# A change to a kernel

A Trainium2 kernel in raw Bass. Each change is traced through the code before it is run; then its result is given, and at the end why.

## The inputs

From the reference program:

~~~python
kernel_name = 'mk_adaln_d1_jaxref_r4_863b99'
~~~

The reference program's inputs, by name, type and shape:

~~~text
L0_attn_x: float32 [8, 1024, 256]
L0_attn_wq: float32 [256, 256]
L0_attn_wk_a: float32 [64, 256]
L0_attn_wk_b: float32 [256, 64]
L0_attn_wv_a: float32 [64, 256]
L0_attn_wv_b: float32 [256, 64]
L0_attn_wo: float32 [256, 256]
L0_ffn_wqkv: float32 [2, 256, 1536]
L0_ffn_q_scale: float32 [2, 64]
L0_ffn_k_scale: float32 [2, 64]
L0_ffn_wo: float32 [2, 512, 256]
L0_ffn_ln_g: float32 [2, 256]
L0_ffn_ln_b: float32 [2, 256]
L0_ffn_w1: float32 [2, 256, 1364]
L0_ffn_b1: float32 [2, 1364]
L0_ffn_w2: float32 [2, 682, 256]
L0_ffn_b2: float32 [2, 256]
L0_c: float32 [8, 256]
L0_wmod: float32 [256, 1536]
~~~

## The kernel

This version passes the check below. Parts that the changes do not touch are left out, as marked.

~~~python
from contextlib import ExitStack
import numpy as np
import concourse.bass as bass
from concourse import mybir
ALU = mybir.AluOpType
ACT = mybir.ActivationFunctionType
# ... lines 7 to 12 stand in the diff
KT = D // P
NH, HD = 16, 16
LAT = 64
DEPTH, HEADS, DH = 2, 8, 64
WIN = 128
NW = N // WIN
INNER = HEADS * DH
HID = D * 4 * 2 // 3
HB = -(-HID // P)
HL = HID - (HB - 1) * P
# ... lines 23 to 25 left out
CT = 4
CH = CT * P
NC = B * N // CH
# ... lines 29 to 33 left out
K_PARTS = (0, 0, 0, 1, 1, 2)
SROWS = len(Q_PARTS) * HD
# ... lines 36 to 41 stand in the diff
        self.sem, self.per, self.k = sem, per, 0
    def upto(self, n, c=None):
        return n * self.per + (self.per if c is None else c)
# ... lines 45 to 62 left out
    def upto(self, n):
        return n // len(self.sems) * self.per + self.per
# ... lines 65 to 70 left out
    half = np.arange(0, DH, 2, dtype=f)
# ... lines 72 to 88 left out
def build(nc, a, out):
    with ExitStack() as ctx:
# ... lines 91 to 102 left out
        with ExitStack() as first:
            w = {
                "wq": first.enter_context(nc.sbuf_tensor("wqT", [P, KT, D], F32)),
                "wa": first.enter_context(nc.sbuf_tensor("waT", [P, KT, P], F32)),
                "wkb": first.enter_context(nc.sbuf_tensor("wkbT", [P, D], F32)),
                "wvb": first.enter_context(nc.sbuf_tensor("wvbT", [P, D], F32)),
                "wo": first.enter_context(nc.sbuf_tensor("woT", [P, KT, D], F32)),
# ... lines 110 to 135 left out
def setup(nc, a, ident, identb, w, mod_d, trig_d, hi_d):
    with ExitStack() as ctx:
        def sb(name, shape, dt=F32):
            return ctx.enter_context(nc.sbuf_tensor(name, shape, dt))
        def sem(name):
            return ctx.enter_context(nc.semaphore(name))
# ... lines 142 to 158 left out
        ps = [ctx.enter_context(nc.psum_tensor(f"ps_set{i}", [P, 512], F32)) for i in range(8)]
        loaded, turned, steps, silu, stored = (sem("set_loaded"), sem("set_turned"), sem("set_steps"),
# ... lines 161 to 163 left out
        with nc.Block() as block:
# ... lines 165 to 227 left out
            def _(dve):
# ... lines 229 to 264 left out
                link(nc.vector.tensor_copy(w["wo"][:].rearrange("p k n -> p (k n)"), ps[1][:]))
                link(nc.vector.tensor_copy(w["wa"][:].rearrange("p k n -> p (k n)"), ps[2][:, 0:D]))
# ... lines 267 to 270 left out
                scale, gate = mods[:, 1:6:3, :], mods[:, 2:6:3, :]
# ... lines 272 to 294 left out
LN_INCS = 3 + RSQRT_INCS
def projections(nc, x, ident, w, mod_d, parts_d, v_d):
    with ExitStack() as ctx:
        def sb(name, shape, dt=F32):
            return ctx.enter_context(nc.sbuf_tensor(name, shape, dt))
        def sig(name, per=1):
            return Signal(ctx.enter_context(nc.semaphore("pj_" + name)), per)
# ... lines 302 to 309 left out
        hT = sb("pj_hT", [P, 2, KT, CH])
# ... lines 311 to 314 left out
        pH = ctx.enter_context(nc.psum_tensor("pj_pH", [P, KT, CH], F32))
# ... lines 316 to 319 left out
        chain = sig("chain", LN_INCS)
        normed = sig("normed")
        modded = sig("modded", 2)
        turned = sig("turned")
# ... lines 324 to 411 left out
                def body(n, p):
                    pool.wait_ge(normed.sem, normed.upto(n))
                    for t_in, t_out, row, op in ((xn, xn, 1, ALU.mult), (xn, hm, 0, ALU.add)):
                        if row == 0:
                            pool.wait_ge(modded.sem, modded.upto(n, 1))
                            if later(n):
                                pool.wait_ge(turned.sem, turned.upto(n - 2))
                        nc.gpsimd.tensor_tensor(t_out[:, p], t_in[:, p],
                                                mrow[:, p, row, :].unsqueeze(1).to_broadcast([P, CT, D]),
                                                op).then_inc(modded.sem, 1)
# ... lines 422 to 437 left out
                        last = nc.tensor.matmul(pL[:], w["wa"][:, k, :], hT[:, p, k, :],
                                                start=(k == 0), stop=(k == KT - 1))
# ... lines 440 to 483 left out
def full_attention(nc, ident, identb, parts_d, v_d, att_d):
    KB = N // P
# ... lines 486 to 492 left out
    with ExitStack() as ctx:
        def sb(name, shape, dt=F32):
            return ctx.enter_context(nc.sbuf_tensor(name, shape, dt))
        def sem(name):
            return ctx.enter_context(nc.semaphore("fa_" + name))
# ... lines 498 to 508 left out
        pS = ctx.enter_context(nc.psum_tensor("fa_pS", [P, T, 512], F32))
        pR = ctx.enter_context(nc.psum_tensor("fa_pR", [P, T, 512], F32))
        pO = ctx.enter_context(nc.psum_tensor("fa_pO", [P, 2, 512], F32))
# ... lines 512 to 517 left out
        summed = Signal(sem("summed"), KB)
# ... lines 519 to 595 left out
                def body(n, s):
                    if not is_first(n):
                        if not (isinstance(n, int) and n + 2 >= GROUPS):
                            load(n + 2, (s + 2) % NB)
                        store(n - 1)
                    if not is_last(n):
                        max_rows(n + 1, (s + 1) % NB)
# ... lines 603 to 668 left out
                def body(n, s):
                    use[0], use[1], use[2] = first_use(n), tile_of(n, s, 0), 0
                    for k in range(KB):
                        rows = step_rows(n, s, k)
                        for h in range(GH):
                            for half in range(2):
                                scores(n, s, k, h, half)
                                for r in rows[2 * h + half:2 * h + half + 1]:
                                    row_scores(*r)
                                if h % 2 == 1 and half == 0:
                                    if k > 0:
                                        sums(n, s, k - 1, h // 2)
                                    elif not is_first(n):
                                        sums(n - 1, (s - 1) % NB, KB - 1, h // 2)
                            if h == 1 and k == KB - 2 and not is_last(n):
                                turn_max(n + 1)
                        if k == 1 and not is_first(n):
                            turn_sums(n - 1)
# ... lines 687 to 698 left out
                def body(n, s):
                    for k in range(KB):
                        for h in range(GH):
                            for half in range(2):
                                u = (k * GH + h) * 2 + half
                                act.wait_ge(scored.sem, scored.upto(n, u + 1))
                                if h == 0 and half == 0 and not (is_first(n) and k < 2):
                                    act.wait_ge(summed.sem, n * KB + k - 1)
                                nc.scalar.activation(Pr[:, k % 2, h, half * 512:(half + 1) * 512],
                                                     pS[:, (s * exped.per + u) % T, :],
                                                     ACT.Exp).then_inc(exped.sem, 1)
                        if k == 0 and not is_first(n):
                            copy_out(n - 1)
# ... lines 712 to 763 left out
                def body(n, s):
                    use[0], use[1], use[2] = first_use(n), tile_of(n, s, 0), 0
                    for k in range(KB):
                        rows = step_rows(n, s, k)
                        turn = k == KB - 2 and not is_last(n)
                        if turn:
                            negative(n + 1)
                        for _, _, j in rows[0:STEP_ROWS // 2]:
                            row_max(j)
                        if turn:
                            max_out(n + 1, (s + 1) % NB)
                        for _, _, j in rows[STEP_ROWS // 2:]:
                            row_max(j)
                        if k == 1 and not is_first(n):
                            divide(n - 1)
# ... lines 779 to 781 left out
def attention_out(nc, x, ident, w, mod_d, att_d, x1_d, lo_dst, hi_dst):
    with ExitStack() as ctx:
        def sb(name, shape, dt=F32):
            return ctx.enter_context(nc.sbuf_tensor(name, shape, dt))
        def sig(name, per=1):
            return Signal(ctx.enter_context(nc.semaphore("ao_" + name)), per)
# ... lines 788 to 800 left out
        pY = ctx.enter_context(nc.psum_tensor("ao_pY", [P, CT, D], F32))
        loaded = arrivals("loaded", 48, R)
        turned, aT_ready, projected = sig("turned"), sig("aT_ready"), sig("projected")
        gated = sig("gated", 2)
        chain = sig("chain", LN_INCS)
        normed = sig("normed")
# ... lines 807 to 846 left out
                def body(n, r):
                    pe.wait_ge(loaded.sems[r], loaded.upto(n))
                    if again(n):
                        pe.wait_ge(aT_ready.sem, aT_ready.upto(n - 1))
                    for t in range(CT):
                        for k in range(KT):
                            last = nc.tensor.transpose(pT[:, k, t * P:(t + 1) * P],
                                                       at[:, r, t, k * P:(k + 1) * P], ident[:])
                    last.then_inc(turned.sem, 1)
                    pe.wait_ge(aT_ready.sem, aT_ready.upto(n))
                    if again(n):
                        pe.wait_ge(gated.sem, gated.upto(n - 1, 1))
                    for t in range(CT):
                        for k in range(KT):
                            last = nc.tensor.matmul(pY[:, t, :], aT[:, k, t * P:(t + 1) * P], w["wo"][:, k, :],
                                                    start=(k == 0), stop=(k == KT - 1))
                    last.then_inc(projected.sem, 1)
# ... lines 864 to 866 left out
                def body(n, r):
                    act.wait_ge(turned.sem, turned.upto(n))
                    if again(n):
                        act.wait_ge(projected.sem, projected.upto(n - 1))
                    nc.scalar.copy(aT[:], pT[:]).then_inc(aT_ready.sem, 1)
# ... lines 872 to 874 left out
                def body(n, r):
                    p = r % 2
                    dve.wait_ge(loaded.sems[r], loaded.upto(n))
                    dve.wait_ge(projected.sem, projected.upto(n))
                    if later(n):
                        dve.wait_ge(stored.sems[p], stored.upto(n - 2))
                    gate = mrow[:, r, 0, :].unsqueeze(1).to_broadcast([P, CT, D])
                    nc.vector.tensor_tensor(x1[:, p], pY[:], gate, ALU.mult).then_inc(gated.sem, 1)
                    dve.wait_ge(gated.sem, gated.upto(n, 1))
                    nc.vector.tensor_tensor(x1[:, p], x1[:, p], xt[:, r], ALU.add).then_inc(gated.sem, 1)
                    dve.wait_ge(gated.sem, gated.upto(n))
                    layer_norm_steps(nc, dve, chain, n, range(LN_INCS), x1[:, p], stats, mv, ve[:], rstd[:], tmp[:])
                    dve.wait_ge(chain.sem, chain.upto(n))
                    if later(n):
                        dve.wait_ge(modded.sem, modded.upto(n - 2, 1))
                    for t in range(CT):
                        last = nc.vector.tensor_scalar(xn[:, p, t, :], x1[:, p, t, :], mv[:, t, 0:1],
                                                       rstd[:, t:t + 1], ALU.subtract, ALU.mult)
                    last.then_inc(normed.sem, 1)
# ... lines 894 to 896 left out
                def body(n, r):
                    p = r % 2
                    pool.wait_ge(normed.sem, normed.upto(n))
                    for t_in, t_out, row, op in ((xn, xn, 2, ALU.mult), (xn, hm, 1, ALU.add)):
                        if row == 1:
                            pool.wait_ge(modded.sem, modded.upto(n, 1))
                            if later(n):
                                pool.wait_ge(stored.sems[p], stored.upto(n - 2))
                        nc.gpsimd.tensor_tensor(t_out[:, p], t_in[:, p],
                                                mrow[:, r, row, :].unsqueeze(1).to_broadcast([P, CT, D]),
                                                op).then_inc(modded.sem, 1)
                drive(pool, body)
# ... lines 909 to 920 stand in the diff
    for name, bufs, k in (("x_in", WIN_BUFS, 48), ("stored", 2, 32)):
        signals[name] = Arrivals([ctx.enter_context(nc.semaphore(f"wa_{name}{p}")) for p in range(bufs)], k)
    return signals
def window_attention(nc, a, layer, ident, trig_d, src, dst, s):
    TILES = B * NW
    PAIRS = HEADS // 2
# ... lines 927 to 930 left out
    with ExitStack() as ctx:
        def sb(name, shape, dt=F32):
# ... lines 933 to 945 stand in the diff
        qa = sb("qa", [P, 2, HEADS, DH])
        qb = sb("qb", [P, 2, HEADS, DH])
        qT = sb("qT", [P, 2, PAIRS, P])
        kT = sb("kT", [P, R, PAIRS, 2, P])
# ... lines 950 to 952 left out
        pr = sb("pr", [P, 2, 2, 2 * WIN])
# ... lines 954 to 960 stand in the diff
        pS, pP, pO = pb("pS", [P, 2, 512]), pb("pP", [P, 512]), pb("pO", [P, PAIRS, P])
# ... lines 962 to 967 stand in the diff
        def early(n, k):
            return isinstance(n, int) and n < k
        def within(n):
            return not isinstance(n, int) or 0 <= n < TILES
        def fresh(n, hp):
            return early(n, 1) and layer == 0 and hp < 2
        def drive(eng, body):
            for i in range(NW):
                body(i, i)
            with eng.Fori(1, B) as b:
# ... lines 978 to 980 left out
                body(i, i % NW)
# ... lines 982 to 989 stand in the diff
                    sp.dma_start(dst_, src_).then_inc(w_in, 16)
# ... lines 991 to 1016 left out
            def _(pe):
                def turn_x(n, r):
# ... lines 1019 to 1021 left out
                    for k in range(KT):
                        last = nc.tensor.transpose(pX[:, k * P:(k + 1) * P], xs[:, r, k, :], ident[:])
                    last.then_inc(s["x_turned"].sem, 1)
                def project(n, j):
                    if j == 2:
                        pe.wait_ge(s["xT_ready"].sem, s["xT_ready"].upto(g(n)))
                        if not early(n, 2):
# ... lines 1029 to 1038 stand in the diff
                        last.then_inc(s["v_done"].sem, 1)
                def turn_qk(n, j):
                    if j == 0:
                        pe.wait_ge(s["rotated"].sem, s["rotated"].upto(g(n)))
                        if within(n + 1):
                            pe.wait_ge(s["xT_ready"].sem, s["xT_ready"].upto(g(n + 1)))
# ... lines 1045 to 1065 left out
                def turn_p(n, hp):
                    pe.wait_ge(s["weighted"].sem, s["weighted"].upto(g(n), hp + 1))
                    if not fresh(n, hp + 1):
                        pe.wait_ge(s["pT_ready"].sem, g(n) * PAIRS + hp)
# ... lines 1070 to 1074 left out
                    last.then_inc(s["p_turned"].sem, 1)
                def values(n, r, hp):
                    pe.wait_ge(s["pT_ready"].sem, s["pT_ready"].upto(g(n), hp + 1))
                    if hp == 0 and not early(n, 1):
                        pe.wait_ge(s["o_ready"].sem, s["o_ready"].upto(g(n - 1)))
                    for w, kr in enumerate(((r - 1) % R, r % R)):
                        for hh in range(2):
                            last = nc.tensor.matmul(pO[hh * DH:(hh + 1) * DH, hp, :], V[:, kr, 2 * hp + hh, :],
                                                    pT[:, hp % 2, hh, w, :], start=(w == 0), stop=(w == 1))
# ... lines 1084 to 1094 stand in the diff
                    r_att, r_end = w - 2, w - 3
                    if within(att):
                        scores(att, r_att, 0)
                    if within(new):
                        turn_x(new, w % R)
# ... lines 1100 to 1129 left out
            def _(act):
                def x_out(n):
# ... lines 1132 to 1138 stand in the diff
                        act.wait_ge(s["chain"].sem, s["chain"].upto(g(n - 1), 1))
                    nc.scalar.activation(sq[:].rearrange("p (a c) -> p a c", a=2), pQK[:],
                                         ACT.Square).then_inc(s["squared"].sem, 1)
                def v_out(n, r):
                    act.wait_ge(s["v_done"].sem, s["v_done"].upto(g(n)))
                    if not early(n, R):
                        act.wait_ge(s["summed"].sem, s["summed"].upto(g(n - R + 1)))
                    nc.scalar.copy(V[:, r].rearrange("p h c -> p (h c)"), pV[:]).then_inc(s["v_ready"].sem, 1)
# ... lines 1147 to 1160 left out
                def exponentials(n, p, hp):
# ... lines 1162 to 1164 left out
                    for hh in range(2):
                        h = 2 * hp + hh
                        last = nc.scalar.activation(pr[:, hp % 2, hh, :], sm[:, hp % 2, hh, :], ACT.Exp,
                                                    bias=mn[:, p, h:h + 1], scale=-1.0,
                                                    accum_out=rs[:, p, h:h + 1])
                    last.then_inc(s["exped"].sem, 1)
                def p_out(n, hp):
                    act.wait_ge(s["p_turned"].sem, s["p_turned"].upto(g(n), hp + 1))
                    if not fresh(n, hp):
                        act.wait_ge(s["summed"].sem, g(n) * PAIRS + hp - 1)
                    nc.scalar.copy(pT[:, hp % 2].rearrange("p h w t -> p (h w t)"),
                                   pP[:]).then_inc(s["pT_ready"].sem, 1)
                def o_out(n):
# ... lines 1178 to 1185 stand in the diff
                        x_out(new)
                    if within(att):
                        exponentials(att, w % 2, 0)
                    if within(end):
                        o_out(end)
# ... lines 1191 to 1211 left out
            def _(pool):
# ... lines 1213 to 1215 left out
                        pool.wait_ge(s["p_turned"].sem, g(n) * PAIRS + hp - 1)
                    inv = ri[:, p, 2 * hp:2 * hp + 2].unsqueeze(2).to_broadcast([P, 2, 2 * WIN])
                    nc.gpsimd.tensor_tensor(pn[:, hp % 2], pr[:, hp % 2], inv, ALU.mult).then_inc(s["weighted"].sem, 1)
                def body(i, w):
                    if within(i - 2):
                        for hp in range(PAIRS):
                            weigh(i - 2, w % 2, hp)
                drive(pool, body)
            @block.vector
            def _(dve):
# ... lines 1226 to 1231 stand in the diff
                        dve.wait_ge(s["exped"].sem, g(n) * PAIRS + hp - 1)
                    nc.vector.memset(gate[:, hp:hp + 1], 0.0)
# ... lines 1234 to 1244 left out
                def norms(n, steps):
                    c = s["chain"]
                    for k in steps:
# ... lines 1248 to 1251 left out
                        else:
                            dve.wait_ge(c.sem, c.upto(g(n), k))
                            if k == 1:
                                ins = nc.vector.tensor_scalar(ss[:], ss[:], NORM_FLOOR, None, ALU.max)
# ... lines 1256 to 1261 stand in the diff
                                            pQK[:].rearrange("p a (h c) -> p (a h) c", c=DH),
                                            rn[:].unsqueeze(2).to_broadcast([P, 2 * HEADS, DH]),
                                            ALU.mult).then_inc(s["scaled"].sem, 1)
# ... lines 1265 to 1269 left out
                        dve.wait_ge(s["scaled"].sem, s["scaled"].upto(g(n)))
# ... lines 1271 to 1292 left out
                def body(i, w):
                    new, mid, att, end = i, i - 1, i - 2, i - 3
# ... lines 1295 to 1297 left out
                    if within(att):
# ... lines 1299 to 1306 stand in the diff
                        inverse(att, w % 2, 0)
                    if within(mid):
                        scale(mid)
# ... lines 1310 to 1327 left out
                    if within(new):
                        norms(new, range(0, 5))
# ... lines 1330 to 1337 stand in the diff
        signals[name] = Arrivals([ctx.enter_context(nc.semaphore(f"ff_{name}{p}")) for p in range(2)], k)
    return signals
def feed_forward(nc, a, layer, ident, src, dst, x1_d, mod_d, out, s):
    base = layer * NC
    lo_s, hi_s = src
    final = dst is None
# ... lines 1344 to 1351 stand in the diff
        hx = sb("hx", [P, 2, CT, D])
        xo = sb("xo", [P, 2, CT, P])
        xb = sb("xb", [P, 2, CT, D])
# ... lines 1355 to 1363 stand in the diff
            gb = sb("gb", [P, 2, D])
            yg = sb("yg", [P, CT, D])
            yo = sb("yo", [P, 2, CT, D])
        pH = ctx.enter_context(nc.psum_tensor(f"ff{layer}_pH", [P, KT, CH], F32))
        pG = ctx.enter_context(nc.psum_tensor(f"ff{layer}_pG", [P, 2, CH], F32))
        pA = ctx.enter_context(nc.psum_tensor(f"ff{layer}_pA", [P, 2, CH], F32))
# ... lines 1370 to 1377 stand in the diff
            return isinstance(n, int) and n < k
        def drive(eng, body):
            for n in range(2):
                body(n, n)
            with eng.Fori(1, NC // 2) as i:
                for p in range(2):
                    body(i * 2 + p, p)
        with nc.Block() as block:
            @block.sync
# ... lines 1387 to 1398 stand in the diff
                    sp.dma_start(d_, s_).then_inc(w_in, 16)
                with nc.allow_non_contiguous_dma(reason="short vectors, once per layer"):
                    for half in range(2):
                        row = a["L0_ffn_b1"][layer, half * HID:(half + 1) * HID]
                        sp.dma_start(b1[:, half, 0:HB - 1],
                                     row[0:full].rearrange("(k p) -> p k", p=P)).then_inc(w_in, 16)
                        sp.dma_start(b1[0:HL, half, HB - 1:HB],
                                     row[full:HID].rearrange("(p k) -> p k", k=1)).then_inc(w_in, 16)
# ... lines 1407 to 1410 left out
                        sp.wait_ge(s["normed"].sem, s["normed"].upto(g(n - 2)))
                        sp.wait_ge(s["biased"].sem, s["biased"].upto(g(n - 2)))
# ... lines 1413 to 1415 left out
                def load_last(n, p):
                    if not early(n, 2):
                        sp.wait_ge(s["final"].sem, s["final"].upto(n - 2))
                    sp.dma_start(x1[:, p], rows(x1_d, n)).then_inc(s["last_in"].sems[p], 16)
                    src_ = mod_d[bass.ds(n // 2, 1), 5, :].to_broadcast([P, D])
# ... lines 1421 to 1423 left out
                        sp.wait_ge(s["final"].sem, s["final"].upto(n))
# ... lines 1425 to 1428 left out
                        sp.wait_ge(s["summed"].sem, s["summed"].upto(g(n)))
# ... lines 1430 to 1436 left out
                with sp.Fori(0, NC // 2 - 1) as i:
                    for p in range(2):
                        load(i * 2 + 2 + p, p)
                        store(i * 2 + p, p)
                        if final:
                            load_last(i * 2 + 2 + p, p)
                store(NC - 2, 0)
                store(NC - 1, 1)
                sp.wait_ge(s["stored"].sems[0], s["stored"].upto(g(NC - 2)))
# ... lines 1446 to 1453 stand in the diff
                    if steps[0] == 0:
                        dve.wait_ge(s["x_in"].sems[p], s["x_in"].upto(g(n)))
                    layer_norm_steps(nc, dve, c, g(n), [k for k in steps if k < LN_INCS], hx[:, p], stats, mv, ve[:],
                                     rstd[:], tmp[:])
                    if steps[-1] == LN_INCS:
                        dve.wait_ge(c.sem, c.upto(g(n)))
                        if not early(n, 2):
                            dve.wait_ge(s["turned"].sem, s["turned"].upto(g(n - 2)))
                        for t in range(CT):
                            last = nc.vector.tensor_scalar(hn[:, p, t, :], hx[:, p, t, :], mv[:, t, 0:1],
                                                           rstd[:, t:t + 1], ALU.subtract, ALU.mult)
                        last.then_inc(s["normed"].sem, 1)
# ... lines 1466 to 1476 stand in the diff
                    if not early(n, 2):
                        if final:
                            dve.wait_ge(s["final"].sem, s["final"].upto(n - 2))
                        else:
                            dve.wait_ge(s["stored"].sems[p], s["stored"].upto(g(n - 2)))
                    nc.vector.tensor_tensor(y[:, p], pY[:], xb[:, p], ALU.add).then_inc(s["summed"].sem, 1)
                NORM_PARTS = (range(0, 1), range(1, 4), range(4, 8), range(8, 12), range(12, LN_INCS + 1))
                def body(n, p, following=True):
                    for j in range(HB):
# ... lines 1486 to 1494 stand in the diff
                    for p in range(2):
                        body(i * 2 + p, p)
                body(NC - 2, 0)
# ... lines 1498 to 1504 stand in the diff
                        pool.wait_ge(s["summed"].sem, s["summed"].upto(g(n - 2)))
                    for half, x in ((0, hx[:, p, :, 0:P]), (1, xo[:, p])):
# ... lines 1507 to 1512 stand in the diff
                        if not early(n, 1):
                            pool.wait_ge(s["final"].sem, s["final"].upto(n - 1))
                        nc.gpsimd.tensor_tensor(yg[:], y[:, p], gb[:, p, :].unsqueeze(1).to_broadcast([P, CT, D]),
                                                ALU.mult).then_inc(s["scaled"].sem, 1)
                        pool.wait_ge(s["scaled"].sem, s["scaled"].upto(n))
                        if not early(n, 2):
                            pool.wait_ge(s["stored"].sems[p], s["stored"].upto(g(n - 2)))
                        nc.gpsimd.tensor_tensor(yo[:, p], yg[:], x1[:, p], ALU.add).then_inc(s["final"].sem, 1)
# ... lines 1521 to 1527 stand in the diff
                        pe.wait_ge(s["hT_ready"].sem, s["hT_ready"].upto(g(n - 1)))
                    for t in range(CT):
                        for k in range(KT):
                            last = nc.tensor.transpose(pH[:, k, t * P:(t + 1) * P],
# ... lines 1532 to 1556 stand in the diff
                    down(n, n)
                with pe.Fori(0, NC // 2 - 2) as i:
# ... lines 1559 to 1562 left out
                up(NC - 2, 0)
                turn(NC - 1, 1)
                down(NC - 2, 0)
                up(NC - 1, 1)
# ... lines 1567 to 1598 stand in the diff
def kernel(**inputs):
# ... lines 1600 to 1613 left out
~~~

## The check

Each version is built for the chip and then run in the instruction-level simulator with its race detector on. The run must end, and the outputs must be finite and agree with the reference within bounds. A version can fail by a data race, a semaphore race, a deadlock, NaN or inf, wrong values, a read of memory that it has not written, or a refusal by the build. The simulator fills memory that was never written with NaN and refuses most reads of bytes that still belong to an earlier tile. The race detector takes semaphore waits and drains, with what follows from them, as order. Queue order serves between TensorE's matmuls and transposes, except in the row-tile case below; on another engine it does not order a compute instruction's write after an earlier compute instruction's read, whatever the distance. It also counts as data races, when nothing orders them, two engines on one PSUM bank and 32-partition quadrant, reads included; two matmuls from different row tiles of one tiling mode into one bank and quadrant; and two Pool instructions in which different Q7 cores both read or both write the same 16 partitions, the cores being counted from each operand's start partition. A wait on an engine's compute instruction covers its earlier compute instructions. Most reads of SBUF or PSUM bytes last written under another tensor's name are refused, padding included.

## Change 1, to the kernel above

~~~diff
--- before.py
+++ after.py
@@ -7,6 +7,7 @@
 AX = mybir.AxisListType
 F32 = mybir.dt.float32
 BF16 = mybir.dt.bfloat16
+F32R = mybir.dt.float32r
 I32 = mybir.dt.int32
 P = 128
 B, N, D = 8, 1024, 256
@@ -36,6 +37,7 @@
 RSQRT_SEED = 1597463007.0
 RSQRT_STEPS = 3
 RSQRT_INCS = 1 + 3 * RSQRT_STEPS
+SPLIT_PRODUCTS = ((0, 0), (0, 1), (1, 0))
 WIN_BUFS = 4
 class Signal:
     def __init__(self, sem, per=1):
@@ -909,12 +911,12 @@
 def window_signals(nc, ctx):
     pairs = HEADS // 2
     per = dict(
-        x_turned=1, xT_ready=1,
+        x_turned=1, x_high=1, xT_ready=1,
         qk_done=1, v_done=1, v_ready=1,
         squared=1, chain=2 + RSQRT_INCS, scaled=1, rotated=4,
         q_turned=1, k_turned=1, q_ready=1, k_ready=2,
         scored=pairs, masked=pairs, exped=pairs, inverse=pairs, weighted=pairs,
-        p_turned=pairs, pT_ready=pairs, summed=pairs, o_ready=1,
+        p_turned=pairs, pT_ready=pairs, summed=pairs, o_high=1, o_ready=1,
         projected=1, added=1,
     )
     signals = {name: Signal(ctx.enter_context(nc.semaphore("wa_" + name)), k) for name, k in per.items()}
@@ -933,13 +935,15 @@
             return ctx.enter_context(nc.sbuf_tensor(f"wa{layer}_{name}", shape, dt))
         def pb(name, shape):
             return ctx.enter_context(nc.psum_tensor(f"wa{layer}_{name}", shape, F32))
-        wqkv = sb("wqkv", [P, KT, 3 * INNER])
-        wo = sb("wo", [P, INNER // P, D])
+        wqkv = sb("wqkv", [P, 2, KT, 3 * INNER], F32R)
+        wo = sb("wo", [P, 2, INNER // P, D], F32R)
+        wqkv_in = sb("wqkv_in", [P, KT, 3 * INNER])
+        wo_in = sb("wo_in", [P, INNER // P, D])
         trig = sb("trig", [P, NW, 4, DH])
         mask = sb("mask", [P, 2, 2 * WIN])
         xs = sb("xs", [P, R, 2, P])
         xo = sb("xo", [P, R, P])
-        xT = sb("xT", [P, KT, P])
+        xT = sb("xT", [P, 2, KT, P], F32R)
         sq = sb("sq", [P, 2 * INNER])
         ss, rn, rt = sb("ss", [P, 2 * HEADS]), sb("rn", [P, 2 * HEADS]), sb("rt", [P, 2 * HEADS])
         qn = sb("qn", [P, 2, HEADS, DH])
@@ -954,7 +958,7 @@
         rs, ri = sb("rs", [P, 2, HEADS]), sb("ri", [P, 2, HEADS])
         pn = sb("pn", [P, 2, 2, 2 * WIN])
         pT = sb("pT", [P, 2, 2, 2, P])
-        oT = sb("oT", [P, PAIRS, P])
+        oT = sb("oT", [P, 2, PAIRS, P], F32R)
         x2 = sb("x2", [P, 2, 2, P])
         gate = sb("gate", [P, PAIRS])
         pQK, pV, pM = pb("pQK", [P, 2, INNER]), pb("pV", [P, INNER]), pb("pM", [P, 512])
@@ -962,6 +966,7 @@
         pX, pY = pM[:, 0:D], pM[:, D:2 * D]
         w_in = ctx.enter_context(nc.semaphore(f"wa{layer}_w_in"))
         zeroed = ctx.enter_context(nc.semaphore(f"wa{layer}_zeroed"))
+        w_split = ctx.enter_context(nc.semaphore(f"wa{layer}_w_split"))
         W_LOADS = 4
         def g(n):
             return n + base
@@ -982,8 +987,8 @@
         with nc.Block() as block:
             @block.sync
             def _(sp):
-                for dst_, src_ in ((wqkv[:], a["L0_ffn_wqkv"][layer].rearrange("(k p) n -> p k n", p=P)),
-                                   (wo[:], a["L0_ffn_wo"][layer].rearrange("(k p) n -> p k n", p=P)),
+                for dst_, src_ in ((wqkv_in[:], a["L0_ffn_wqkv"][layer].rearrange("(k p) n -> p k n", p=P)),
+                                   (wo_in[:], a["L0_ffn_wo"][layer].rearrange("(k p) n -> p k n", p=P)),
                                    (trig[:].rearrange("p w a c -> p w (a c)"),
                                     trig_d[layer].rearrange("w p c -> p w c")),
                                    (mask[:], a["mask"].rearrange("w p c -> p w c"))):
@@ -1029,10 +1034,11 @@
                             pe.wait_ge(s["k_ready"].sem, s["k_ready"].upto(g(n - 2)))
                     if j == 0 and not early(n, 1):
                         pe.wait_ge(s["scaled"].sem, s["scaled"].upto(g(n - 1)))
-                    for k in range(KT):
+                    products = [(k, x, y) for k in range(KT) for x, y in SPLIT_PRODUCTS]
+                    for i, (k, x, y) in enumerate(products):
                         out = pQK[:, j, :] if j < 2 else pV[:]
-                        last = nc.tensor.matmul(out, xT[:, k, :], wqkv[:, k, j * INNER:(j + 1) * INNER],
-                                                start=(k == 0), stop=(k == KT - 1))
+                        last = nc.tensor.matmul(out, xT[:, x, k, :], wqkv[:, y, k, j * INNER:(j + 1) * INNER],
+                                                start=(i == 0), stop=(i == len(products) - 1))
                     if j == 1:
                         last.then_inc(s["qk_done"].sem, 1)
                     if j == 2:
@@ -1084,11 +1090,12 @@
                     last.then_inc(s["summed"].sem, 1)
                 def project_out(n):
                     pe.wait_ge(s["o_ready"].sem, s["o_ready"].upto(g(n)))
-                    for hp in range(PAIRS):
-                        last = nc.tensor.matmul(pY, oT[:, hp, :], wo[:, hp, :],
-                                                start=(hp == 0), stop=(hp == PAIRS - 1))
+                    products = [(hp, x, y) for hp in range(PAIRS) for x, y in SPLIT_PRODUCTS]
+                    for i, (hp, x, y) in enumerate(products):
+                        last = nc.tensor.matmul(pY, oT[:, x, hp, :], wo[:, y, hp, :],
+                                                start=(i == 0), stop=(i == len(products) - 1))
                     last.then_inc(s["projected"].sem, 1)
-                pe.wait_ge(w_in, 16 * W_LOADS)
+                pe.wait_ge(w_split, 4)
                 pe.wait_ge(zeroed, 2)
                 def body(i, w):
                     new, mid, att, end = i, i - 1, i - 2, i - 3
@@ -1132,7 +1139,7 @@
                     act.wait_ge(s["x_turned"].sem, s["x_turned"].upto(g(n)))
                     if not early(n, 1):
                         act.wait_ge(s["qk_done"].sem, s["qk_done"].upto(g(n - 1)))
-                    nc.scalar.copy(xT[:].rearrange("p k t -> p (k t)"), pX).then_inc(s["xT_ready"].sem, 1)
+                    nc.scalar.copy(xT[:, 0].rearrange("p k t -> p (k t)"), pX).then_inc(s["x_high"].sem, 1)
                 def square(n):
                     act.wait_ge(s["qk_done"].sem, s["qk_done"].upto(g(n)))
                     if not early(n, 1):
@@ -1178,8 +1185,11 @@
                     act.wait_ge(s["summed"].sem, s["summed"].upto(g(n)))
                     if not early(n, 1):
                         act.wait_ge(s["projected"].sem, s["projected"].upto(g(n - 1)))
-                    nc.scalar.copy(oT[:], pO[:]).then_inc(s["o_ready"].sem, 1)
+                    nc.scalar.copy(oT[:, 0], pO[:]).then_inc(s["o_high"].sem, 1)
                 act.wait_ge(zeroed, 2)
+                act.wait_ge(w_in, 16 * W_LOADS)
+                nc.scalar.copy(wqkv[:, 0], wqkv_in[:]).then_inc(w_split, 1)
+                nc.scalar.copy(wo[:, 0], wo_in[:]).then_inc(w_split, 1)
                 def body(i, w):
                     new, mid, att, end = i, i - 1, i - 2, i - 3
                     if within(new):
@@ -1226,6 +1236,10 @@
                 nc.vector.memset(kT[:], 0.0).then_inc(zeroed, 1)
                 nc.vector.memset(V[:, R - 1], 0.0).then_inc(zeroed, 1)
                 dve.wait_ge(w_in, 16 * W_LOADS)
+                dve.wait_ge(w_split, 2)
+                nc.vector.tensor_tensor(wqkv[:, 1], wqkv_in[:], wqkv[:, 0].bitcast(F32),
+                                        ALU.subtract).then_inc(w_split, 1)
+                nc.vector.tensor_tensor(wo[:, 1], wo_in[:], wo[:, 0].bitcast(F32), ALU.subtract).then_inc(w_split, 1)
                 def masks(n, w, hp):
                     dve.wait_ge(s["scored"].sem, s["scored"].upto(g(n), hp + 1))
                     if not fresh(n, hp):
@@ -1256,6 +1270,15 @@
                             else:
                                 ins = rsqrt_step(nc, k - 2, ss[:], rn[:], rt[:])
                         ins.then_inc(c.sem, 1)
+                def split_x(n):
+                    dve.wait_ge(s["x_high"].sem, s["x_high"].upto(g(n)))
+                    nc.vector.tensor_tensor(xT[:, 1].rearrange("p k t -> p (k t)"), pX,
+                                            xT[:, 0].rearrange("p k t -> p (k t)").bitcast(F32),
+                                            ALU.subtract).then_inc(s["xT_ready"].sem, 1)
+                def split_o(n):
+                    dve.wait_ge(s["o_high"].sem, s["o_high"].upto(g(n)))
+                    nc.vector.tensor_tensor(oT[:, 1], pO[:], oT[:, 0].bitcast(F32),
+                                            ALU.subtract).then_inc(s["o_ready"].sem, 1)
                 def scale(n):
                     dve.wait_ge(s["chain"].sem, s["chain"].upto(g(n)))
                     nc.vector.tensor_tensor(qa[:].rearrange("p a h c -> p (a h) c"),
@@ -1299,8 +1322,12 @@
                         masks(att, w_att, 0)
                     if within(mid):
                         norms(mid, range(7, 9))
+                    if within(new):
+                        split_x(new)
                     if within(att):
                         masks(att, w_att, 1)
+                    if within(end):
+                        split_o(end)
                     if within(mid):
                         norms(mid, range(9, LAST))
                     if within(att):
@@ -1330,8 +1357,8 @@
                 drive(dve, body)
 def ffn_signals(nc, ctx):
     per = dict(
-        chain=LN_INCS, normed=1, biased=2, turned=1, hT_ready=2,
-        gated=HB, lifted=HB, gelu=HB, mixed=HB, y_done=1, summed=1, scaled=1, final=1,
+        chain=LN_INCS, normed=1, biased=2, turned=1, hT_ready=2 * KT, h_split=1,
+        gated=HB, lifted=HB, gelu=HB, mixed=HB, u_high=HB, u_split=HB, y_done=1, summed=1, scaled=1, final=1,
     )
     signals = {name: Signal(ctx.enter_context(nc.semaphore("ff_" + name)), k) for name, k in per.items()}
     for name, k in dict(x_in=48, last_in=32, stored=32).items():
@@ -1344,8 +1371,10 @@
     with ExitStack() as ctx:
         def sb(name, shape, dt=F32):
             return ctx.enter_context(nc.sbuf_tensor(f"ff{layer}_{name}", shape, dt))
-        w1 = sb("w1", [P, KT, 2, HB * P])
-        w2 = sb("w2", [P, HB, D])
+        w1 = sb("w1", [P, 2, KT, 2, HB * P], F32R)
+        w2 = sb("w2", [P, 2, HB, D], F32R)
+        w1_in = sb("w1_in", [P, KT, 2, HB * P])
+        w2_in = sb("w2_in", [P, HB, D])
         b1 = sb("b1", [P, 2, HB])
         b2 = sb("b2", [P, D])
         lg, lb = sb("lg", [P, KT]), sb("lb", [P, KT])
@@ -1355,9 +1384,11 @@
         stats, mv = sb("stats", [P, CT, 6]), sb("mv", [P, CT, 2])
         ve, rstd, tmp = sb("ve", [P, CT]), sb("rstd", [P, CT]), sb("tmp", [P, CT])
         hn = sb("hn", [P, 2, CT, D])
-        hT = sb("hT", [P, 2, KT, CH])
+        hF = sb("hF", [P, KT, CH])
+        hT = sb("hT", [P, 2, 2, KT, CH], F32R)
         gl = sb("gl", [P, 2, CH])
-        u = sb("u", [P, HB, CH])
+        uF = sb("uF", [P, 2, CH])
+        u = sb("u", [P, 2, HB, CH], F32R)
         y = sb("y", [P, 2, CT, D])
         if final:
             x1 = sb("x1", [P, 2, CT, D])
@@ -1370,8 +1401,9 @@
         pY = ctx.enter_context(nc.psum_tensor(f"ff{layer}_pY", [P, CT, D], F32))
         w_in = ctx.enter_context(nc.semaphore(f"ff{layer}_w_in"))
         zeroed = ctx.enter_context(nc.semaphore(f"ff{layer}_zeroed"))
+        w_split = ctx.enter_context(nc.semaphore(f"ff{layer}_w_split"))
         full = (HB - 1) * P
-        LOADS = 10
+        LOADS = 11
         def g(n):
             return n + base
         def early(n, k):
@@ -1387,12 +1419,12 @@
             def _(sp):
                 sp.wait_ge(zeroed, 3)
                 loads = [
-                    (w2[:, 0:HB - 1, :], a["L0_ffn_w2"][layer, 0:full].rearrange("(k p) n -> p k n", p=P)),
-                    (w2[0:HL, HB - 1, :], a["L0_ffn_w2"][layer, full:HID]),
+                    (w2_in[:, 0:HB - 1, :], a["L0_ffn_w2"][layer, 0:full].rearrange("(k p) n -> p k n", p=P)),
+                    (w2_in[0:HL, HB - 1, :], a["L0_ffn_w2"][layer, full:HID]),
                     (b2[:], a["L0_ffn_b2"][layer:layer + 1, :].to_broadcast([P, D])),
                 ]
                 for half in range(2):
-                    loads.append((w1[:, :, half, 0:HID],
+                    loads.append((w1_in[:, :, half, 0:HID],
                                   a["L0_ffn_w1"][layer, :, half * HID:(half + 1) * HID]
                                   .rearrange("(k p) n -> p k n", p=P)))
                 for d_, s_ in loads:
@@ -1446,8 +1478,8 @@
                 sp.wait_ge(s["stored"].sems[1], s["stored"].upto(g(NC - 1)))
             @block.vector
             def _(dve):
-                nc.vector.memset(w1[:, :, :, full:HB * P], 0.0).then_inc(zeroed, 1)
-                nc.vector.memset(w2[:, HB - 1, :], 0.0).then_inc(zeroed, 1)
+                nc.vector.memset(w1_in[:, :, :, full:HB * P], 0.0).then_inc(zeroed, 1)
+                nc.vector.memset(w2_in[:, HB - 1, :], 0.0).then_inc(zeroed, 1)
                 nc.vector.memset(b1[:], 0.0).then_inc(zeroed, 1)
                 def norm(n, p, steps):
                     c = s["chain"]
@@ -1466,11 +1498,17 @@
                 def mix(n, j):
                     dve.wait_ge(s["gelu"].sem, s["gelu"].upto(g(n), j + 1))
                     dve.wait_ge(s["lifted"].sem, s["lifted"].upto(g(n), j + 1))
-                    if j == 0 and not early(n, 1):
-                        dve.wait_ge(s["y_done"].sem, s["y_done"].upto(g(n - 1)))
-                    nc.vector.scalar_tensor_tensor(out=u[:, j, :], in0=pA[:, j % 2, :], scalar=b1[:, 0, j:j + 1],
+                    if not (early(n, 1) and layer == 0 and j < 2):
+                        dve.wait_ge(s["u_split"].sem, g(n) * HB + j - 1)
+                    nc.vector.scalar_tensor_tensor(out=uF[:, j % 2, :], in0=pA[:, j % 2, :], scalar=b1[:, 0, j:j + 1],
                                                    in1=gl[:, j % 2, :], op0=ALU.add,
                                                    op1=ALU.mult).then_inc(s["mixed"].sem, 1)
+                def split_h(n, p):
+                    dve.wait_ge(s["hT_ready"].sem, s["hT_ready"].upto(g(n)))
+                    if not early(n, 2):
+                        dve.wait_ge(s["lifted"].sem, s["lifted"].upto(g(n - 2)))
+                    nc.vector.tensor_tensor(hT[:, p, 1], hF[:], hT[:, p, 0].bitcast(F32),
+                                            ALU.subtract).then_inc(s["h_split"].sem, 1)
                 def finish(n, p):
                     dve.wait_ge(s["y_done"].sem, s["y_done"].upto(g(n)))
                     dve.wait_ge(s["biased"].sem, s["biased"].upto(g(n)))
@@ -1486,9 +1524,15 @@
                         mix(n, j)
                         if following and j < len(NORM_PARTS):
                             norm(n + 1, 1 - p, NORM_PARTS[j])
+                    if following:
+                        split_h(n + 1, 1 - p)
                     finish(n, p)
                 norm(0, 0, range(LN_INCS + 1))
-                dve.wait_ge(w_in, 16 * 11)
+                split_h(0, 0)
+                dve.wait_ge(w_in, 16 * LOADS)
+                dve.wait_ge(w_split, 2)
+                nc.vector.tensor_tensor(w1[:, 1], w1_in[:], w1[:, 0].bitcast(F32), ALU.subtract).then_inc(w_split, 1)
+                nc.vector.tensor_tensor(w2[:, 1], w2_in[:], w2[:, 0].bitcast(F32), ALU.subtract).then_inc(w_split, 1)
                 for n in range(2):
                     body(n, n)
                 with dve.Fori(1, NC // 2 - 1) as i:
@@ -1498,7 +1542,7 @@
                 body(NC - 1, 1, following=False)
             @block.gpsimd
             def _(pool):
-                pool.wait_ge(w_in, 16 * 11)
+                pool.wait_ge(w_in, 16 * LOADS)
                 def body(n, p):
                     pool.wait_ge(s["x_in"].sems[p], s["x_in"].upto(g(n)))
                     if not early(n, 2):
@@ -1507,6 +1551,10 @@
                         nc.gpsimd.tensor_tensor(xb[:, p, :, half * P:(half + 1) * P], x,
                                                 b2[:, half * P:(half + 1) * P].unsqueeze(1).to_broadcast([P, CT, P]),
                                                 ALU.add).then_inc(s["biased"].sem, 1)
+                    for j in range(HB):
+                        pool.wait_ge(s["u_high"].sem, s["u_high"].upto(g(n), j + 1))
+                        nc.gpsimd.tensor_tensor(u[:, 1, j, :], uF[:, j % 2, :], u[:, 0, j, :].bitcast(F32),
+                                                ALU.subtract).then_inc(s["u_split"].sem, 1)
                     if final:
                         pool.wait_ge(s["summed"].sem, s["summed"].upto(g(n)))
                         pool.wait_ge(s["last_in"].sems[p], s["last_in"].upto(n))
@@ -1521,7 +1569,7 @@
                 drive(pool, body)
             @block.tensor
             def _(pe):
-                pe.wait_ge(w_in, 16 * 11)
+                pe.wait_ge(w_in, 16 * LOADS)
                 def turn(n, p):
                     pe.wait_ge(s["normed"].sem, s["normed"].upto(g(n)))
                     if not early(n, 1):
@@ -1532,25 +1580,29 @@
                                                        hn[:, p, t, k * P:(k + 1) * P], ident[:])
                     last.then_inc(s["turned"].sem, 1)
                 def up(n, p):
-                    pe.wait_ge(s["hT_ready"].sem, s["hT_ready"].upto(g(n)))
+                    pe.wait_ge(s["h_split"].sem, s["h_split"].upto(g(n)))
                     for j in range(HB):
                         for half, ps, done, freed in ((1, pG, "gated", "gelu"), (0, pA, "lifted", "mixed")):
                             if not (early(n, 1) and layer == 0 and j < 2):
                                 pe.wait_ge(s[freed].sem, g(n) * HB + j - 1)
-                            for k in range(KT):
-                                last = nc.tensor.matmul(ps[:, j % 2, :], w1[:, k, half, j * P:(j + 1) * P],
-                                                        hT[:, p, k, :], start=(k == 0), stop=(k == KT - 1))
+                            products = [(k, x, y) for k in range(KT) for x, y in SPLIT_PRODUCTS]
+                            for i, (k, x, y) in enumerate(products):
+                                last = nc.tensor.matmul(ps[:, j % 2, :], w1[:, x, k, half, j * P:(j + 1) * P],
+                                                        hT[:, p, y, k, :], start=(i == 0),
+                                                        stop=(i == len(products) - 1))
                             last.then_inc(s[done].sem, 1)
                 def down(n, p):
-                    pe.wait_ge(s["mixed"].sem, s["mixed"].upto(g(n)))
+                    pe.wait_ge(s["u_split"].sem, s["u_split"].upto(g(n)))
                     if not early(n, 1):
                         pe.wait_ge(s["summed"].sem, s["summed"].upto(g(n - 1)))
                     for t in range(CT):
-                        for j in range(HB):
-                            last = nc.tensor.matmul(pY[:, t, :], u[:, j, t * P:(t + 1) * P], w2[:, j, :],
-                                                    start=(j == 0), stop=(j == HB - 1))
+                        products = [(j, x, y) for j in range(HB) for x, y in SPLIT_PRODUCTS]
+                        for i, (j, x, y) in enumerate(products):
+                            last = nc.tensor.matmul(pY[:, t, :], u[:, x, j, t * P:(t + 1) * P], w2[:, y, j, :],
+                                                    start=(i == 0), stop=(i == len(products) - 1))
                     last.then_inc(s["y_done"].sem, 1)
                 turn(0, 0)
+                pe.wait_ge(w_split, 4)
                 for n in range(2):
                     up(n, n)
                     turn(n + 1, (n + 1) % 2)
@@ -1567,32 +1619,46 @@
                 down(NC - 1, 1)
             @block.scalar
             def _(act):
-                act.wait_ge(w_in, 16 * 11)
+                act.wait_ge(w_in, 16 * LOADS)
+                nc.scalar.copy(w1[:, 0], w1_in[:]).then_inc(w_split, 1)
+                nc.scalar.copy(w2[:, 0], w2_in[:]).then_inc(w_split, 1)
                 def h_out(n, p):
                     act.wait_ge(s["turned"].sem, s["turned"].upto(g(n)))
+                    if not early(n, 1):
+                        act.wait_ge(s["h_split"].sem, s["h_split"].upto(g(n - 1)))
                     if not early(n, 2):
                         act.wait_ge(s["lifted"].sem, s["lifted"].upto(g(n - 2)))
                     for k in range(KT):
-                        nc.scalar.activation(hT[:, p, k, :], pH[:, k, :], ACT.Identity, bias=lb[:, k:k + 1],
-                                             scale=lg[:, k:k + 1]).then_inc(s["hT_ready"].sem, 1)
-                def gelus(n, p):
-                    for j in range(HB):
-                        act.wait_ge(s["gated"].sem, s["gated"].upto(g(n), j + 1))
-                        if not (early(n, 1) and layer == 0 and j < 2):
-                            act.wait_ge(s["mixed"].sem, g(n) * HB + j - 1)
-                        nc.scalar.activation(gl[:, j % 2, :], pG[:, j % 2, :], ACT.Gelu,
-                                             bias=b1[:, 1, j:j + 1]).then_inc(s["gelu"].sem, 1)
+                        for dst_ in (hF[:, k, :], hT[:, p, 0, k, :]):
+                            nc.scalar.activation(dst_, pH[:, k, :], ACT.Identity, bias=lb[:, k:k + 1],
+                                                 scale=lg[:, k:k + 1]).then_inc(s["hT_ready"].sem, 1)
+                def gelu(n, j):
+                    act.wait_ge(s["gated"].sem, s["gated"].upto(g(n), j + 1))
+                    if not (early(n, 1) and layer == 0 and j < 2):
+                        act.wait_ge(s["mixed"].sem, g(n) * HB + j - 1)
+                    nc.scalar.activation(gl[:, j % 2, :], pG[:, j % 2, :], ACT.Gelu,
+                                         bias=b1[:, 1, j:j + 1]).then_inc(s["gelu"].sem, 1)
+                def u_high(n, j):
+                    act.wait_ge(s["mixed"].sem, s["mixed"].upto(g(n), j + 1))
+                    if j == 0 and not early(n, 1):
+                        act.wait_ge(s["y_done"].sem, s["y_done"].upto(g(n - 1)))
+                    nc.scalar.copy(u[:, 0, j, :], uF[:, j % 2, :]).then_inc(s["u_high"].sem, 1)
+                def body(n, p, following=True):
+                    gelu(n, 0)
+                    for j in range(1, HB):
+                        gelu(n, j)
+                        u_high(n, j - 1)
+                    u_high(n, HB - 1)
+                    if following:
+                        h_out(n + 1, 1 - p)
                 h_out(0, 0)
                 for n in range(2):
-                    gelus(n, n)
-                    h_out(n + 1, (n + 1) % 2)
-                with act.Fori(0, NC // 2 - 2) as i:
+                    body(n, n)
+                with act.Fori(1, NC // 2 - 1) as i:
                     for p in range(2):
-                        gelus(i * 2 + 2 + p, p)
-                        h_out(i * 2 + 3 + p, 1 - p)
-                gelus(NC - 2, 0)
-                h_out(NC - 1, 1)
-                gelus(NC - 1, 1)
+                        body(i * 2 + p, p)
+                body(NC - 2, 0)
+                body(NC - 1, 1, following=False)
 _INS = ["L0_attn_x", "L0_attn_wq", "L0_attn_wk_a", "L0_attn_wk_b", "L0_attn_wv_a", "L0_attn_wv_b", "L0_attn_wo",
         "L0_ffn_wqkv", "L0_ffn_q_scale", "L0_ffn_k_scale", "L0_ffn_wo", "L0_ffn_ln_g", "L0_ffn_ln_b", "L0_ffn_w1",
         "L0_ffn_b1", "L0_ffn_w2", "L0_ffn_b2", "L0_c", "L0_wmod"]
~~~

### Trace

1. Hunks in order.
   - Constants: `F32R`, `SPLIT_PRODUCTS`.
   - `window_signals`: `x_high`, `o_high`.
   - Window buffers: F32R `wqkv`, `wo`, `xT`, `oT`, each with a high/low axis of 2; F32 staging `wqkv_in`, `wo_in`; semaphore `w_split`.
   - Window SP: loads go to staging. PE: `project` and `project_out` take three products per k; start wait is `w_split` 4. ACT: `x_out` and `o_out` write halves 0; weight copies. DVE: weight residues, `split_x`, `split_o`.
   - `ffn_signals`: `hT_ready=2 * KT`, `h_split`, `u_high`, `u_split`. Buffers: `w1`, `w2`, `hT`, `u` split; `hF`, `uF`, `w1_in`, `w2_in` new. `LOADS` 10 to 11.
   - FFN engines: memsets move to staging; `mix` writes `uF`; `split_h` on DVE; Pool computes `u[:, 1]`; PE waits change; ACT gets one `body`.

2. Weight loads. HID = 682, HB = 6, full = 640, HL = 42. Does every byte of `w1_in` and `w2_in` have a writer? The memset covers columns 640..767 of `w1_in`, and DMAs write 0..681. `w2_in[:, 5, :]` is zeroed, and DMAs fill blocks 0..4 and 42 rows of block 5. SP waits `zeroed` 3 first. All bytes are written under the new names. Increments are 2+1+2 in `loads` plus 2 per half for `b1`, giving 9. The remaining two loads are in left-out lines, and the passing code waited for 16 * 11, so `LOADS = 11` agrees.

3. `w_split`, both blocks. ACT posts two, and DVE does `wait_ge(w_split, 2)` before posting its own two; PE waits 4. Can a DVE increment satisfy the DVE wait? Its increments follow that wait on its queue, so the value 2 comes only from ACT. No ambiguity.

4. FFN start. Does it stall? DVE runs `norm(0, 0, ...)`, then `split_h(0, 0)` waits `hT_ready` = 4. ACT copies the weights after `w_in`, then `h_out(0, 0)` waits `turned` 1. PE issues `turn(0, 0)` before `pe.wait_ge(w_split, 4)`, so `turned` does not need `w_split`. DVE then does the two residues, `w_split` reaches 4, and `up(0)` finds `h_split` 1. The start drains.

5. The `uF` ring, two slots. `mix(n, j)` waits `u_split` at g(n)*6 + j - 1. For n = 0, j = 2 that is 1: residue 0 is done. Pool took it after `u_high` 1, so ACT's read of slot 0 is also done. For n = 1, j = 0 the value is 5, covering j = 4 of n = 0, the last user of slot 0. Layer 1, n = 0, j = 0: 95, already held. Cycle? ACT order is gelu 0, gelu 1, high 0, gelu 2, high 1. `gelu(n, 2)` waits `mixed` 1; `mix(0, 2)` needs gelu 2, and `u_split` 1 from high 0, which ACT issues before gelu 2. Last: high 5 needs `mixed` 6, whose `mix(0, 5)` needs residue 3. It flows.

6. `u` against the previous `down`. The DVE wait on `y_done` is gone from `mix`; who protects `u`? ACT's `u_high` at j = 0 waits `y_done` of n - 1, and Pool writes `u[:, 1, j]` only after `u_high`, which carries that order. `down` waits the full `u_split`, which follows all highs and residues. Closed.

7. `hF` and `hT`. `hF` is single. `h_out(n)` waits `h_split` of n - 1, so DVE has finished reading it. `hT[:, p]` waits `lifted` of n - 2 on both ACT and DVE; `lifted` j = 5 is the last matmul of `up`. `turn` rewrites `pH` after `hT_ready.upto(g(n - 1))`, now 4 per trip, matching two activations for each of KT = 2.

8. Middle trip for deadlock. DVE body(n): the six mixes interleave with `norm(n + 1)`, finished at j = 4. `split_h(n + 1)` needs ACT `h_out(n + 1)`, after `u_high(n, 5)`, and PE `turn(n + 1)`, which follows `up(n)`. Pool reaches n's residues after its bias add, while the final part waits `summed(n)` afterwards. `finish(n)` waits `y_done(n)`, from `down(n)`, and `biased(n)`, already posted. `load(n + 2)` waits `biased(n)`, posted early in Pool's trip. No loop of waits. Trips: ACT `Fori(1, 7)` gives n = 2..13, then comes 14, and last 15 with `following=False`, the same as DVE.

9. Window `xT` and bank `pM`. `split_x(n)` reads `pX` after `x_high`, so ACT and DVE do not read the bank together. Could PE write `pM` meanwhile? `turn_qk(mid, 0)` waits `xT_ready` of n + 1, which is now DVE's signal. `project_out(end)` writes `pY` in this bank after `o_ready(end)`; DVE issues `split_o(end)` after `split_x(new)`, so that wait covers the earlier read. `turn_x(n + 1)` follows `project(n)`, which waited `xT_ready(n)`. Rewrite of both halves: ACT waits `qk_done` of n - 1, and DVE inherits it. The j = 2 product holds the `xT_ready` wait, which is consistent with it being issued first.

10. Window `oT` and `pO`. `o_out` waits `summed` and `projected` of n - 1; `split_o` follows `o_high`; `values` at hp = 0 waits `o_ready` of the previous tile. Both reads of the `pO` bank are closed before PE writes again.

11. Window order question: `split_o(end)` sits after `masks(att, w_att, 1)`, so does PE issue scores of pair 1 before anything needing `o_ready(end)`? The printed lines show `scores(att, r_att, 0)` then `turn_x`; the rest of the PE body is left out. `masks` at hp = 1 needs only `scored` and a small `exped` count that ACT supplies before `o_out`. Nothing printed closes a cycle; this stays a residual risk.

12. Operands. Pool touches only SBUF (`uF`, `u`); the Trainium skill's PSUM page bars it from PSUM. `split_x` and `split_o` have one PSUM input and one SBUF input, inside the one-PSUM-input limit on that page. Matmul outputs stay at 512 columns or fewer, F32, and both operands are F32R, written as F32R by ACT, DVE or Pool. The three products start once and stop once per group; `pY` groups run one after another.

13. Space. FFN in the final layer: w1 24576, w2 12288, staging 18432, hT 16384, u 24576, hF, uF and gl 12288, the other listed buffers about 60 KB: roughly 169 KB in all. The Trainium skill's SBUF page gives about 208 KiB usable. Ample.

14. Values. High is rounded to F32R, low is the residue, and high*high + high*low + low*high drops only low*low. `hF` and `hT[:, p, 0]` come from the same activation, so the residue matches.

15. Forecast: a pass is likelier than any fault. The riskiest new access is DVE's second read of `pX` in the shared `pM` bank, closed by `xT_ready` in `turn_qk` and by DVE's order before `o_ready`. The remaining doubts are the left-out window PE order and builder rules for F32R.

Verdict before the run: it passes the check (chance of passing: 75 in 100).

### Result

The version passed the check.

## Why change 1 passed

A near version failed with a semaphore race:

~~~text
SemaphoreRace: Pool (I-15433) waits for semaphore $214 ff0_w_in >= 144, which can be met by SP (I-14742) (incremented it to 16), SP (I-14743) (incremented it to 32), SP (I-14744) (incremented it to 48), SP (I-14745) (incremented it to 64), SP (I-14746) (incremented it to 80), SP (I-14747) (incremented it to 96), SP (I-14748) (incremented it to 112), SP (I-14749) (incremented it to 128), SP (I-14750) (incremented it to 144) and also by SP (I-14744) (incremented it to 48), SP (I-14745) (incremented it to 64), SP (I-14746) (incremented it to 80), SP (I-14747) (incremented it to 96), SP (I-14748) (incremented it to 112), SP (I-14749) (incremented it to 128), SP (I-14750) (incremented it to 144), [cut]
~~~

From that version to this one:

~~~diff
--- before.py
+++ after.py
@@ -1404,5 +1404,5 @@
         w_split = ctx.enter_context(nc.semaphore(f"ff{layer}_w_split"))
         full = (HB - 1) * P
-        LOADS = 9
+        LOADS = 11
         def g(n):
             return n + base
~~~

The easiest thing to break was the FFN load count. `LOADS = 10` becomes `LOADS = 11`, and the waits written `16 * 11` become `16 * LOADS`, so this constant now decides them. The printed lines give nine increments of 16 on `w_in`: five from `loads` (two `w2_in`, `b2`, two `w1_in`) and four for `b1`. The rest are in left-out lines; the earlier passing wait for `16 * 11` implies two more. At 176 only all eleven together meet the wait.

With `LOADS = 9` the wait is for 144. The message says Pool's wait on `ff0_w_in >= 144` can be met by I-14742 to I-14750, and also by a set that starts at I-14744, leaving out the first two. That is what the message reports as a semaphore race, which the check counts as a failure: different sets of increments can meet one wait. The cut list likely ends in the two left-out loads.

The Trainium skill's DMA page agrees that completions are not in issue order, and only the full count means everything landed. At 144 a load could still be in flight.

The other new handshakes hold too: `w_split` reaches 2 only through ACT, and `mix` waits `u_split` before reusing a `uF` slot.

On a chip. No chip run of this version is shown, and a pass in the simulator leaves that open.

The trace in hindsight. The forecast was right. Step 2 decided it: it counted nine printed increments and matched `LOADS = 11` against the earlier `16 * 11`, which is the constant the near version got wrong. It rested on left-out lines for the last two loads; the message, whose second set skips two of the nine, supports that count. Step 15 named the shared `pM` bank as the riskiest access instead, and no near run tests that. The pass settles, for the simulator, step 11's doubt about the left-out PE order and step 15's doubt about builder rules for F32R.

To carry over. When a change turns a literal DMA wait into a named count, count every DMA that increments that semaphore, because a wait below the full total can be met by different sets of loads when a load left out of the count is ordered neither after the wait nor after the loads it counts.
